# A change to a kernel

A Trainium2 kernel in Tile for eight cores. Each change is traced through the code before it is run; then its result is given, and at the end why.

## The inputs

From the reference program:

~~~python
kernel_name = 'mk_seq_postln_d1_jaxref_r4_80aa3b'
~~~

The reference program's inputs, by name, type and shape, before any split over the cores:

~~~text
L0_attn_x: bfloat16 [8, 512, 256]
L0_attn_ln1_w: bfloat16 [256]
L0_attn_ln1_b: bfloat16 [256]
L0_attn_Wqk: bfloat16 [64, 256]
L0_attn_bqk: bfloat16 [64]
L0_attn_Wv: bfloat16 [512, 256]
L0_attn_bv: bfloat16 [512]
L0_attn_Wg: bfloat16 [512, 256]
L0_attn_bg: bfloat16 [512]
L0_attn_Wo: bfloat16 [256, 512]
L0_attn_bo: bfloat16 [256]
L0_attn_ln2_w: bfloat16 [256]
L0_attn_ln2_b: bfloat16 [256]
L0_attn_gamma: bfloat16 [4, 64]
L0_attn_beta: bfloat16 [4, 64]
L0_attn_pos_emb: bfloat16 [65]
L0_ffn_Wfc_s: bfloat16 [256, 1024]
L0_ffn_bfc_s: bfloat16 [1024]
L0_ffn_Wproj_s: bfloat16 [1024, 256]
L0_ffn_bproj_s: bfloat16 [256]
L0_ffn_Wr: bfloat16 [256, 8]
L0_ffn_Wfc: bfloat16 [8, 256, 1024]
L0_ffn_bfc: bfloat16 [8, 1024]
L0_ffn_Wproj: bfloat16 [8, 1024, 256]
L0_ffn_bproj: bfloat16 [8, 256]
~~~

## The kernel

This version passes the check below. Lines that stand in the diff are not repeated here, as marked.

~~~python
import numpy as np
import ml_dtypes
import concourse.bass as bass
from concourse import mybir
AF = mybir.ActivationFunctionType
# ... lines 6 to 352 stand in the diff
~~~

## The check

Each version is built for the chip and then run in the instruction-level simulator with its race detector on. The run must end, and the outputs must be finite and agree with the reference within bounds. A version can fail by a data race, a semaphore race, a deadlock, NaN or inf, wrong values, a read of memory that it has not written, or a refusal by the build. The simulator fills memory that was never written with NaN and refuses most reads of bytes that still belong to an earlier tile. Tile gives a tile its slot at its first write; tiles of one tag take their slots in the order in which the code first writes them, while other ready work may be reordered; a deadlock over slots is found when the kernel is built.

## Change 1, to the kernel above

~~~diff
--- before.py
+++ after.py
@@ -6,347 +6,441 @@
 OP = mybir.AluOpType
 BF = mybir.dt.bfloat16
 F32 = mybir.dt.float32
+F16 = mybir.dt.float16
 U32 = mybir.dt.uint32
-U16 = mybir.dt.uint16
 I32 = mybir.dt.int32
-F16 = mybir.dt.float16
+E = mybir.EngineType
 def input_shard_spec():
     return {"L0_attn_x": (("core_a", "core_b", "hbm"), None, None)}
 def _consts():
     P = 128
+    r = np.arange(P)
     ident = np.eye(P, dtype=np.float32)
-    r = np.arange(P)
+    swap = np.where(r < 64, r, 64 + (r - 64 + 32) % 64)
+    perm = np.zeros((P, P), np.float32)
+    perm[swap, r] = 1.0
     ff = (r[:, None] % 64 == r[None, :] % 64).astype(np.float32)
     one0 = np.zeros((P, P), np.float32)
     one0[0] = 1.0
+    flip = np.zeros((P, P), np.float32)
+    flip[r, (r // 64) * 64 + 63 - r % 64] = 1.0
+    ones = np.ones((P, P), np.float32)
+    ut = (r[:, None] < r[None, :]).astype(np.float32)
     half = 32
     pos = np.arange(512, dtype=np.float32)
     inv = (np.float32(10000.0) ** (-np.arange(half, dtype=np.float32) / np.float32(half))).astype(np.float32)
     sinu = pos[:, None] * inv[None, :]
     sin, cos = np.sin(sinu).T, np.cos(sinu).T
     cs = np.concatenate([cos, cos, -sin, sin], 0)
-    flip = ident[::-1]
-    ones = np.ones((P, P), np.float32)
-    ut = (r[:, None] < r[None, :]).astype(np.float32)
-    a = np.concatenate([ident, ff, one0, cs, flip, ones, ut], 1).astype(ml_dtypes.bfloat16)
-    iota = np.broadcast_to(np.arange(1, 513, dtype=np.float16)[None], (P, 512)).copy()
-    iota8 = np.broadcast_to(np.arange(8, dtype=np.float32)[None], (P, 8))
-    q16 = (r[:, None] // 16 == np.arange(8)[None]).astype(np.float32)
-    r16 = (r[:, None] % 16 == r[None, :] % 16).astype(np.float32)
-    return a, iota, np.concatenate([iota8, q16, r16], 1).astype(np.float32)
+    a = np.concatenate([ident, perm], 1).astype(ml_dtypes.bfloat16)
+    b = np.concatenate([ff, one0, flip, cs, ones, ut], 1).astype(ml_dtypes.bfloat16)
+    iota2 = np.broadcast_to(2 * np.arange(1024)[None], (P, 1024))
+    iotat = np.broadcast_to(np.arange(512)[None], (P, 512))
+    aux = np.zeros((P, 4, 4))
+    aux[:, :, 0] = r[:, None] + 128 * np.arange(4)[None]
+    h = np.concatenate([iota2, iotat, aux.reshape(P, 16)], 1).astype(np.float16)
+    iota8 = np.broadcast_to(np.arange(8)[None], (P, 8))
+    slotid = r[:, None] + 128 * np.arange(8)[None]
+    f = np.concatenate([iota8, slotid], 1).astype(np.float32)
+    return a, b, h, f
 def kernel(tc, ins, outs):
     nc = tc.nc
     out = outs[0]
     I = {k.replace("L0_attn_", "").replace("L0_ffn_", "f_"): v for k, v in ins.items()}
     cd = [nc.inline_tensor(v, name=f"k_consts{i}") for i, v in enumerate(_consts())]
     rdram = nc.dram_tensor("k_rel", [1, 128], BF)
+    V, S, G, T = nc.vector, nc.scalar, nc.gpsimd, nc.tensor
+    def row2(ap):
+        return ap.rearrange("(r c) -> r c", c=128)
     with (
         tc.sbuf_pool(name="w", bufs=1) as wp,
         tc.sbuf_pool(name="sb", bufs=2) as sb,
-        tc.psum_pool(name="ps", bufs=2) as ps,
+        tc.psum_pool(name="ps", bufs=1) as ps,
     ):
-        x = wp.tile([128, 4, 256], BF, name="x")
+        def W(shape, dt, name):
+            return wp.tile(shape, dt, name=name)
+        def mm(shape=(128, 512), dt=F32):
+            return ps.tile(list(shape), dt, name="mm", tag="mm", bufs=4)
+        def tp(shape=(128, 1024), dt=BF):
+            return ps.tile(list(shape), dt, name="tp", tag="tp", bufs=2)
+        neghalf = W([128, 4], F32, "neghalf")
+        G.memset(neghalf[:], -0.5)
+        vec = W([128, 128], BF, "vec")
+        V.memset(vec[:], 0.0)
+        brow = W([128, 1024], BF, "brow")
+        V.memset(brow[:], 0.0)
+        pe = W([1, 65], BF, "pe")
+        nc.scalar.dma_start(out=pe[:], in_=I["pos_emb"][None, :])
+        x = W([128, 4, 256], BF, "x")
         nc.sync.dma_start(out=x[:], in_=I["x"][0].rearrange("(c p) d -> p c d", p=128))
-        cst = wp.tile([128, 1280], BF, name="cst")
-        nc.sync.dma_start(out=cst[:], in_=cd[0][:, :])
-        ident, ff, one0, cs = cst[:, 0:128], cst[:, 128:256], cst[:, 256:384], cst[:, 384:896]
-        flip, ones, ut = cst[:, 896:1024], cst[:, 1024:1152], cst[:, 1152:1280]
-        iota = wp.tile([128, 512], F16, name="iota")
-        nc.scalar.dma_start(out=iota[:], in_=cd[1][:, :])
-        cf = wp.tile([128, 144], F32, name="cf")
-        nc.scalar.dma_start(out=cf[:], in_=cd[2][:, :])
-        iota8, q16, r16 = cf[:, 0:8], cf[:, 8:16], cf[:, 16:144]
-        wqk = wp.tile([128, 256], BF, name="wqk")
-        nc.sync.dma_start(out=wqk[0:64], in_=I["Wqk"][:, :])
-        nc.sync.dma_start(out=wqk[64:96], in_=I["Wqk"][32:64])
-        nc.sync.dma_start(out=wqk[96:128], in_=I["Wqk"][0:32])
-        wv = wp.tile([128, 4, 256], BF, name="wv")
-        nc.sync.dma_start(out=wv[:], in_=I["Wv"].rearrange("(c p) d -> p c d", p=128))
-        wg = wp.tile([128, 4, 256], BF, name="wg")
-        nc.sync.dma_start(out=wg[:], in_=I["Wg"].rearrange("(c p) d -> p c d", p=128))
-        wo = wp.tile([128, 2, 512], BF, name="wo")
-        nc.sync.dma_start(out=wo[:], in_=I["Wo"].rearrange("(c p) d -> p c d", p=128))
-        vec = wp.tile([128, 128], BF, name="vec")
-        nc.vector.memset(vec[:], 0.0)
+        ca = W([128, 256], BF, "ca")
+        nc.sync.dma_start(out=ca[:], in_=cd[0][:, :])
+        ident, perm = ca[:, 0:128], ca[:, 128:256]
+        wqk = W([128, 256], BF, "wqk")
+        nc.sync.dma_start(out=wqk[:], in_=bass.AP(tensor=I["Wqk"], offset=0, ap=[[0, 2], [256, 64], [1, 256]]))
         q = nc.scalar
         q.dma_start(out=vec[96:97, 0:64], in_=I["bqk"][None, :])
         q.dma_start(out=vec[97:101, 0:64], in_=I["gamma"][:, :])
         q.dma_start(out=vec[101:105, 0:64], in_=I["beta"][:, :])
-        q.dma_start(out=vec[76:78], in_=I["ln1_w"].rearrange("(r c) -> r c", c=128))
-        q.dma_start(out=vec[78:80], in_=I["ln1_b"].rearrange("(r c) -> r c", c=128))
-        q.dma_start(out=vec[72:76], in_=I["bg"].rearrange("(r c) -> r c", c=128))
-        q.dma_start(out=vec[64:72], in_=I["f_bfc_s"].rearrange("(r c) -> r c", c=128))
+        q.dma_start(out=vec[76:78], in_=row2(I["ln1_w"]))
+        q.dma_start(out=vec[78:80], in_=row2(I["ln1_b"]))
+        q.dma_start(out=vec[72:76], in_=row2(I["bg"]))
+        wv = W([128, 4, 256], BF, "wv")
+        nc.sync.dma_start(out=wv[:], in_=I["Wv"].rearrange("(c p) d -> p c d", p=128))
+        cb = W([128, 1152], BF, "cb")
+        nc.sync.dma_start(out=cb[:], in_=cd[1][:, :])
+        ff, one0, flip, cs = cb[:, 0:128], cb[:, 128:256], cb[:, 256:384], cb[:, 384:896]
+        ones, ut = cb[:, 896:1024], cb[:, 1024:1152]
+        q.dma_start(out=brow[0:1, 0:512], in_=I["bv"][None, :])
+        wg = W([128, 4, 256], BF, "wg")
+        nc.sync.dma_start(out=wg[:], in_=I["Wg"].rearrange("(c p) d -> p c d", p=128))
+        wo = W([128, 2, 512], BF, "wo")
+        nc.sync.dma_start(out=wo[:], in_=I["Wo"].rearrange("(c p) d -> p c d", p=128))
+        rel = W([1, 128], BF, "rel")
+        V.tensor_copy(rel[:], pe[:, 32:33].to_broadcast([1, 128]))
+        V.tensor_copy(rel[:, 63:96], pe[:, 0:33])
+        V.tensor_copy(rel[:, 31:63], pe[:, 32:0:-1])
+        nc.sync.dma_start(out=rdram[0:1, 0:128], in_=rel[:, 0:128])
+        hank = W([128, 64], BF, "hank")
+        nc.sync.dma_start(out=hank[:], in_=bass.AP(tensor=rdram, offset=0, ap=[[0, 2], [1, 64], [1, 64]]))
+        q.dma_start(out=vec[64:72], in_=row2(I["f_bfc_s"]))
         q.dma_start(out=vec[0:64], in_=I["f_bfc"].rearrange("e (r c) -> (e r) c", c=128))
         q.dma_start(out=vec[80:96], in_=I["f_bproj"].rearrange("e (r c) -> (e r) c", c=128))
-        brow = wp.tile([128, 1024], BF, name="brow")
-        nc.gpsimd.memset(brow[:], 0.0)
-        q.dma_start(out=brow[0:1, 0:512], in_=I["bv"][None, :])
         q.dma_start(out=brow[0:1, 512:768], in_=I["bo"][None, :])
         q.dma_start(out=brow[0:1, 768:1024], in_=I["f_bproj_s"][None, :])
-        w2 = wp.tile([128, 256], BF, name="w2")
+        w2 = W([128, 256], BF, "w2")
         q.dma_start(out=w2[:], in_=I["ln2_w"][None, :].to_broadcast([128, 256]))
-        b2 = wp.tile([128, 256], BF, name="b2")
+        b2 = W([128, 256], BF, "b2")
         q.dma_start(out=b2[:], in_=I["ln2_b"][None, :].to_broadcast([128, 256]))
-        wr = wp.tile([128, 2, 8], BF, name="wr")
+        wr = W([128, 2, 8], BF, "wr")
         q.dma_start(out=wr[:], in_=I["f_Wr"].rearrange("(c p) e -> p c e", p=128))
-        pe = wp.tile([1, 65], BF, name="pe")
-        q.dma_start(out=pe[:], in_=I["pos_emb"][None, :])
-        rel = wp.tile([1, 128], BF, name="rel")
-        g = nc.gpsimd
-        g.tensor_copy(rel[:], pe[:, 32:33].to_broadcast([1, 128]))
-        g.tensor_copy(rel[:, 63:96], pe[:, 0:33])
-        hank = wp.tile([128, 128], BF, name="hank")
-        nc.gpsimd.memset(hank[:], -1e30)
-        g.tensor_copy(rel[:, 31:63], pe[:, 32:0:-1])
-        nc.sync.dma_start(out=rdram[0:1, 0:128], in_=rel[:, 0:128])
-        for h in range(2):
-            nc.sync.dma_start(
-                out=hank[64 * h : 64 * h + 64, 64 - 64 * h : 128 - 64 * h],
-                in_=bass.AP(tensor=rdram, offset=0, ap=[[1, 64], [1, 64]]),
-            )
+        ch = W([128, 1552], F16, "ch")
+        q.dma_start(out=ch[:], in_=cd[2][:, :])
+        iota2, iotat, aux = ch[:, 0:1024], ch[:, 1024:1536], ch[:, 1536:1552].rearrange("p (c a) -> p c a", c=4)
+        cf = W([128, 16], F32, "cf")
+        q.dma_start(out=cf[:], in_=cd[3][:, :])
+        iota8, slotid = cf[:, 0:8], cf[:, 8:16]
         wfc, wpj = [], []
         srcs = [(I["f_Wfc_s"], I["f_Wproj_s"])] + [(I["f_Wfc"][e], I["f_Wproj"][e]) for e in range(8)]
         for e in range(9):
-            a = wp.tile([128, 2, 1024], BF, name=f"wfc{e}")
+            a = W([128, 2, 1024], BF, f"wfc{e}")
             nc.sync.dma_start(out=a[:], in_=srcs[e][0].rearrange("(c p) h -> p c h", p=128))
-            b = wp.tile([128, 8, 256], BF, name=f"wpj{e}")
+            b = W([128, 8, 256], BF, f"wpj{e}")
             nc.sync.dma_start(out=b[:], in_=srcs[e][1].rearrange("(c p) h -> p c h", p=128))
             wfc.append(a)
             wpj.append(b)
-        yT = wp.tile([128, 4096, 2], BF, name="yT")
-        nc.gpsimd.memset(yT[:], 0.0)
-        neghalf = wp.tile([128, 4], F32, name="neghalf")
-        nc.gpsimd.memset(neghalf[:], -0.5)
-        def ln_stats(srcs):
-            st = sb.tile([128, 4, 6], F32, name="st")
-            mv = sb.tile([128, 4, 2], F32, name="mv")
+        big = W([128, 8, 1024], BF, "big")
+        vg = W([128, 8, 512], BF, "vg")
+        xga = W([128, 2, 1536], BF, "xga")
+        G.memset(xga[:, :, 1024:1536], 0.0)
+        yTa = W([128, 2, 1536], BF, "yTa")
+        yte = [W([128, 2, 512], BF, f"yte{i}") for i in range(3)]
+        for t in yte:
+            G.memset(t[:], 0.0)
+        def ln_stats(c, src, st, mv):
+            V.bn_stats(st[:, c, :], src)
+            V.bn_aggr(mv[:, c, :], st[:, c, :])
+        def rstd(mv, cs_):
+            n = cs_.stop - cs_.start
+            ve = sb.tile([128, n], F32, name="ve")
+            V.tensor_scalar(ve[:], mv[:, cs_, 1], 1e-5, None, OP.add)
+            rs = sb.tile([128, n], F32, name="rs", bufs=4)
+            G.tensor_tensor(rs[:], ve[:], neghalf[:, 0:n], OP.pow)
+            return rs
+        def transp(dst, blocks, idn=None, eng=None):
+            t = tp()
+            for n, b in enumerate(blocks):
+                T.transpose(t[:, 128 * n : 128 * n + 128], b, ident if idn is None else idn)
+            (eng or V.tensor_copy)(dst, t[:, : 128 * len(blocks)])
+        def flat(t):
+            return t[:].rearrange("p a b -> p (a b)")
+        st = W([128, 4, 6], F32, "st1")
+        mv = W([128, 4, 2], F32, "mv1")
+        xn = W([128, 4, 256], BF, "xn")
+        for c in range(4):
+            ln_stats(c, x[:, c, :], st, mv)
+        rs = rstd(mv, slice(0, 4))
+        for c in range(4):
+            V.tensor_scalar(xn[:, c, :], x[:, c, :], mv[:, c, 0:1], rs[:, c : c + 1], OP.subtract, OP.mult)
+        wqkT = W([128, 2, 128], BF, "wqkT")
+        transp(flat(wqkT), [wqk[:, 128 * k : 128 * k + 128] for k in range(2)], perm, S.copy)
+        V.tensor_copy(vec[96:105, 64:96], vec[96:105, 32:64])
+        V.tensor_copy(vec[96:105, 96:128], vec[96:105, 0:32])
+        cols = W([128, 128], F32, "cols")
+        transp(cols[:], [vec[:]], None, S.copy)
+        wvT = W([128, 2, 512], BF, "wvT")
+        transp(flat(wvT), [wv[:, j, 128 * k : 128 * k + 128] for k in range(2) for j in range(4)], None, S.copy)
+        xT = W([128, 2, 512], BF, "xT")
+        for k in range(2):
+            t = tp((128, 512))
             for c in range(4):
-                nc.vector.bn_stats(st[:, c, :], srcs[c])
-                nc.vector.bn_aggr(mv[:, c, :], st[:, c, :])
-            ve = sb.tile([128, 4], F32, name="ve")
-            nc.vector.tensor_scalar(ve[:], mv[:, :, 1], 1e-5, None, OP.add)
-            rs = sb.tile([128, 4], F32, name="rs")
-            nc.gpsimd.tensor_tensor(rs[:], ve[:], neghalf[:], OP.pow)
-            return mv, rs
-        def transp(dst, blocks):
-            t = ps.tile([128, 1024], BF, name="tp")
-            for n, b in enumerate(blocks):
-                nc.tensor.transpose(t[:, 128 * n : 128 * n + 128], b, ident)
-            nc.vector.tensor_copy(dst, t[:, : 128 * len(blocks)])
-        nc.vector.tensor_copy(vec[96:105, 64:96], vec[96:105, 32:64])
-        nc.vector.tensor_copy(vec[96:105, 96:128], vec[96:105, 0:32])
-        bias = wp.tile([128, 128], F32, name="bias")
-        bp = ps.tile([128, 128], F32, name="mm")
-        nc.tensor.matmul(bp[:], flip, hank[:], start=True, stop=True)
-        nc.vector.tensor_copy(bias[:], bp[:])
-        cols = wp.tile([128, 128], F32, name="cols")
-        transp(cols[:], [vec[:]])
-        wqkT = wp.tile([128, 2, 128], BF, name="wqkT")
-        transp(wqkT[:].rearrange("p a b -> p (a b)"), [wqk[:, 128 * k : 128 * k + 128] for k in range(2)])
-        wvT = wp.tile([128, 2, 512], BF, name="wvT")
-        transp(wvT[:].rearrange("p a b -> p (a b)"), [wv[:, j, 128 * k : 128 * k + 128] for k in range(2) for j in range(4)])
-        wgT = wp.tile([128, 2, 512], BF, name="wgT")
-        transp(wgT[:].rearrange("p a b -> p (a b)"), [wg[:, j, 128 * k : 128 * k + 128] for k in range(2) for j in range(4)])
-        woT = wp.tile([128, 4, 256], BF, name="woT")
-        transp(woT[:].rearrange("p a b -> p (a b)"), [wo[:, j, 128 * k : 128 * k + 128] for k in range(4) for j in range(2)])
-        mv, rs = ln_stats([x[:, c, :] for c in range(4)])
-        xn = wp.tile([128, 4, 256], BF, name="xn")
-        for c in range(4):
-            nc.vector.tensor_scalar(xn[:, c, :], x[:, c, :], mv[:, c, 0:1], rs[:, c : c + 1], OP.subtract, OP.mult)
-        xT = wp.tile([128, 2, 512], BF, name="xT")
-        t = ps.tile([128, 1024], BF, name="tp")
+                T.transpose(t[:, 128 * c : 128 * c + 128], xn[:, c, 128 * k : 128 * k + 128], ident)
+            V.tensor_scalar(xT[:, k, :], t[:], cols[:, 76 + k : 77 + k], cols[:, 78 + k : 79 + k], OP.mult, OP.add)
+        wgT = W([128, 2, 512], BF, "wgT")
+        transp(flat(wgT), [wg[:, j, 128 * k : 128 * k + 128] for k in range(2) for j in range(4)], None, S.copy)
+        u_ps = mm()
         for k in range(2):
+            T.matmul(u_ps[:], wqkT[:, k, :], xT[:, k, :], start=k == 0, stop=k == 1)
+        u = W([128, 512], BF, "u")
+        S.activation(u[:], u_ps[:], AF.Silu, bias=cols[:, 96:97])
+        TT = {}
+        for h in (2, 0, 3, 1):
+            tt = W([128, 512], BF, f"T{h}")
+            V.tensor_scalar(tt[:], u[:], cols[:, 97 + h : 98 + h], cols[:, 101 + h : 102 + h], OP.mult, OP.add)
+            V.tensor_tensor(tt[:], tt[:], cs, OP.mult)
+            TT[h] = tt
+        Tqq, Tlq, Tqk, Tlk = (TT[h] for h in range(4))
+        v = vg[:, 0:4, :]
+        for c in range(4):
+            p = mm()
+            for k in range(2):
+                T.matmul(p[:], xT[:, k, 128 * c : 128 * c + 128], wvT[:, k, :], start=k == 0, stop=False)
+            T.matmul(p[:], one0, brow[:, 0:512], start=False, stop=True)
+            S.activation(v[:, c, :], p[:], AF.Silu)
+        bias = W([128, 128], F32, "bias")
+        V.memset(bias[:], -1e30)
+        bp = mm((128, 64))
+        T.matmul(bp[:], flip, hank[:], start=True, stop=True)
+        V.tensor_copy(bias[0:64, 0:64], bp[0:64])
+        V.tensor_copy(bias[64:128, 64:128], bp[64:128])
+        kf = W([128, 512], BF, "kf")
+        p = mm()
+        T.matmul(p[:], ff, Tqk[:], start=True, stop=True)
+        V.tensor_copy(kf[:], p[:])
+        p = mm()
+        for c in range(4):
+            s_ = slice(128 * c, 128 * c + 128)
+            T.matmul(p[:, s_], kf[:, s_], Tqq[:, s_], start=True, stop=True)
+        z = W([128, 4, 128], F32, "z")
+        V.scalar_tensor_tensor(z[:], p[:].rearrange("p (a b) -> p a b", a=4), 1.0 / 64, bias[:, None, :].to_broadcast([128, 4, 128]), OP.mult, OP.add)
+        at = W([128, 4, 128], BF, "at")
+        V.scalar_tensor_tensor(at[:], z[:], 0.0, z[:], OP.max, OP.mult)
+        gT = vg[:, 4:8, :]
+        for j in range(4):
+            p = mm()
+            for k in range(2):
+                T.matmul(p[:], wgT[:, k, 128 * j : 128 * j + 128], xT[:, k, :], start=k == 0, stop=k == 1)
+            S.activation(gT[:, j, :], p[:], AF.Silu, bias=cols[:, 72 + j : 73 + j])
+        lk = W([128, 4, 128], BF, "lk")
+        p = mm()
+        for c in range(4):
+            s_ = slice(128 * c, 128 * c + 128)
+            T.matmul(p[:, s_], Tlk[:, s_], ff, start=True, stop=True)
+        V.tensor_copy(flat(lk), p[:])
+        p = mm()
+        for c in range(4):
+            T.matmul(p[:], lk[:, c, :], v[:, c, :], start=c == 0, stop=c == 3)
+        kv = W([128, 512], BF, "kv")
+        V.tensor_scalar(kv[:], p[:], 1.0 / 512, None, OP.mult)
+        woT = W([128, 4, 256], BF, "woT")
+        transp(flat(woT), [wo[:, j, 128 * k : 128 * k + 128] for k in range(4) for j in range(2)])
+        xb = W([128, 4, 256], F32, "xb")
+        G.tensor_tensor(xb[:], x[:], b2[:, None, :].to_broadcast([128, 4, 256]), OP.add)
+        gd = W([128, 4, 512], BF, "gd")
+        for j in range(4):
+            p = mm()
+            T.matmul(p[:], kv[:, 128 * j : 128 * j + 128], Tlq[:], start=True, stop=False)
             for c in range(4):
-                nc.tensor.transpose(t[:, 512 * k + 128 * c : 512 * k + 128 * c + 128], xn[:, c, 128 * k : 128 * k + 128], ident)
-            nc.vector.tensor_scalar(xT[:, k, :], t[:, 512 * k : 512 * k + 512], cols[:, 76 + k : 77 + k], cols[:, 78 + k : 79 + k], OP.mult, OP.add)
-        u_ps = ps.tile([128, 512], F32, name="mm")
+                T.matmul(p[:, 128 * c : 128 * c + 128], v[:, c, 128 * j : 128 * j + 128], at[:, c, :], start=False, stop=c == 3)
+            V.tensor_tensor(gd[:, j, :], p[:], gT[:, j, :], OP.mult)
+        x2 = W([128, 4, 256], BF, "x2")
+        x2T = W([128, 2, 512], BF, "x2T")
+        y1 = W([128, 4, 256], F32, "y1")
+        st2, mv2 = W([128, 4, 6], F32, "st2"), W([128, 4, 2], F32, "mv2")
+        st3, mv3 = W([128, 4, 6], F32, "st3"), W([128, 4, 2], F32, "mv3")
+        for h in range(2):
+            ao = mm((128, 2, 256))
+            cc = slice(2 * h, 2 * h + 2)
+            for i in range(2):
+                c = 2 * h + i
+                for j in range(4):
+                    T.matmul(ao[:, i, :], gd[:, j, 128 * c : 128 * c + 128], woT[:, j, :], start=j == 0, stop=False)
+                T.matmul(ao[:, i, :], one0, brow[:, 512:768], start=False, stop=True)
+                ln_stats(c, ao[:, i, :], st2, mv2)
+            rs = rstd(mv2, cc)
+            for i in range(2):
+                V.tensor_scalar(y1[:, 2 * h + i, :], ao[:, i, :], mv2[:, 2 * h + i, 0:1], rs[:, i : i + 1], OP.subtract, OP.mult)
+            V.tensor_tensor(y1[:, cc, :], y1[:, cc, :], w2[:, None, :].to_broadcast([128, 2, 256]), OP.mult)
+            V.tensor_tensor(y1[:, cc, :], y1[:, cc, :], xb[:, cc, :], OP.add)
+            for i in range(2):
+                ln_stats(2 * h + i, y1[:, 2 * h + i, :], st3, mv3)
+            rs = rstd(mv3, cc)
+            for i in range(2):
+                c = 2 * h + i
+                V.tensor_scalar(x2[:, c, :], y1[:, c, :], mv3[:, c, 0:1], rs[:, i : i + 1], OP.subtract, OP.mult)
+            t = tp((128, 2, 256))
+            for k in range(2):
+                for i in range(2):
+                    T.transpose(t[:, k, 128 * i : 128 * i + 128], x2[:, 2 * h + i, 128 * k : 128 * k + 128], ident)
+            S.copy(x2T[:, :, 256 * h : 256 * h + 256], t[:])
+        lg_ps = mm((128, 4, 8))
+        for c in range(4):
+            for k in range(2):
+                T.matmul(lg_ps[:, c, :], x2T[:, k, 128 * c : 128 * c + 128], wr[:, k, :], start=k == 0, stop=k == 1)
+        lg = W([128, 4, 8], F32, "lg")
+        V.tensor_copy(lg[:], lg_ps[:])
+        mx = W([128, 4, 8], F32, "mx")
+        mi = W([128, 4, 8], U32, "mi")
+        for c in range(4):
+            V.max(mx[:, c, :], lg[:, c, :])
+        for c in range(4):
+            V.max_index(mi[:, c, :], mx[:, c, :], lg[:, c, :])
+        ef = W([128, 4, 2], F32, "ef")
+        V.tensor_copy(ef[:], mi[:, :, 0:2])
+        i8 = iota8[:, None, :].to_broadcast([128, 4, 8])
+        e1, e2 = (ef[:, :, i : i + 1].to_broadcast([128, 4, 8]) for i in range(2))
+        m1, m2, k1, k2 = (W([128, 4, 8], F32, n) for n in ("m1", "m2", "k1", "k2"))
+        V.tensor_tensor(m1[:], i8, e1, OP.is_equal)
+        V.tensor_tensor(m2[:], i8, e2, OP.is_equal)
+        V.tensor_tensor(k1[:], i8, e1, OP.is_gt)
+        V.tensor_tensor(k2[:], i8, e2, OP.is_gt)
+        sel = W([128, 4, 2, 8], BF, "sel")
+        V.tensor_tensor(sel[:, :, 0, :], m1[:], m2[:], OP.add)
+        V.tensor_tensor(sel[:, :, 1, :], k1[:], k2[:], OP.add)
+        d = W([128, 4], F32, "d")
+        V.tensor_tensor(d[:], mx[:, :, 0], mx[:, :, 1], OP.subtract)
+        th = W([128, 4], F32, "th")
+        S.activation(th[:], d[:], AF.Tanh, scale=0.5)
+        rk = mm((128, 6, 8))
+        for c in range(4):
+            for c2 in range(4):
+                T.matmul(rk[:, c, :], ones, sel[:, c2, 1, :], start=c2 == 0, stop=False)
+            for c2 in range(c):
+                T.matmul(rk[:, c, :], ones, sel[:, c2, 0, :], start=False, stop=False)
+            T.matmul(rk[:, c, :], ut, sel[:, c, 0, :], start=False, stop=True)
+        for c in range(4):
+            T.matmul(rk[:, 4:6, :], ones, sel[:, c], start=c == 0, stop=c == 3)
+        cnt = W([1, 16], I32, "cnt")
+        V.tensor_scalar(cnt[:, 0:8], rk[0:1, 4, :], 1.0, None, OP.max)
+        V.tensor_copy(cnt[:, 8:16], rk[0:1, 5, :])
+        tmp = W([128, 4, 2, 8], F32, "tmp")
+        V.tensor_tensor(tmp[:, :, 0, :], m1[:], rk[:, 0:4, :], OP.mult)
+        V.tensor_tensor(tmp[:, :, 1, :], m2[:], rk[:, 0:4, :], OP.mult)
+        sl = W([128, 4, 2], F32, "sl")
+        V.tensor_reduce(sl[:], tmp[:], axis=mybir.AxisListType.X, op=OP.add)
+        sl2 = W([128, 4, 2], F32, "sl2")
+        V.tensor_scalar(sl2[:], sl[:], 2.0, None, OP.mult)
+        ssum, sdif = W([128, 4], F32, "ssum"), W([128, 4], F32, "sdif")
+        V.tensor_tensor(ssum[:], sl[:, :, 0], sl[:, :, 1], OP.add)
+        V.tensor_tensor(sdif[:], sl[:, :, 0], sl[:, :, 1], OP.subtract)
+        V.scalar_tensor_tensor(sdif[:], sdif[:], -1.0, sdif[:], OP.mult, OP.max)
+        V.tensor_copy(aux[:, :, 1], sl[:, :, 0])
+        V.tensor_copy(aux[:, :, 2], th[:])
+        V.tensor_scalar(aux[:, :, 3], th[:], -0.5, 0.5, OP.mult, OP.add)
+        Pm = big[:, 4:8, :].bitcast(F16)
+        for c in range(4):
+            a = sb.tile([128, 1024], F16, name="pa")
+            if c == 3:
+                G.tensor_scalar(a[:], iota2, ssum[:, c : c + 1], 0.0, OP.subtract, OP.abs_max)
+                G.tensor_scalar(Pm[:, c, :], a[:], sdif[:, c : c + 1], None, OP.is_equal)
+            else:
+                V.tensor_scalar(a[:], iota2, sl2[:, c, 0:1], None, OP.is_equal)
+                V.tensor_scalar(Pm[:, c, :], iota2, sl2[:, c, 1:2], None, OP.is_equal)
+                V.tensor_tensor(Pm[:, c, :], Pm[:, c, :], a[:], OP.add)
+        acc = ps.tile([128, 4, 256], F32, name="acc", bufs=1)
+        for h in range(2):
+            T.matmul(acc[:, 2 * h : 2 * h + 2, :], one0, brow[:, None, 768:1024].to_broadcast([128, 2, 256]), start=True, stop=False, skip_group_check=True)
+        hs = big[:, 0:4, :].rearrange("p a (b f) -> p (a b) f", f=512)
+        for j in range(8):
+            p = mm()
+            for k in range(2):
+                T.matmul(p[:], wfc[0][:, k, 128 * j : 128 * j + 128], x2T[:, k, :], start=k == 0, stop=k == 1)
+            S.activation(hs[:, j, :], p[:], AF.Gelu_apprx_tanh, bias=cols[:, 64 + j : 65 + j])
+        for c in range(4):
+            for j in range(8):
+                T.matmul(acc[:, c, :], hs[:, j, 128 * c : 128 * c + 128], wpj[0][:, j, :], start=False, stop=False, skip_group_check=True)
+            for k in range(2):
+                T.matmul(acc[:, c, 128 * k : 128 * k + 128], x2T[:, k, 128 * c : 128 * c + 128], ident, start=False, stop=False, skip_group_check=True)
         for k in range(2):
-            nc.tensor.matmul(u_ps[:], wqkT[:, k, :], xT[:, k, :], start=k == 0, stop=k == 1)
-        u = wp.tile([128, 512], BF, name="u")
-        nc.scalar.activation(u[:], u_ps[:], AF.Silu, bias=cols[:, 96:97])
-        T = []
-        for h in (2, 3, 0, 1):
-            tt = wp.tile([128, 512], BF, name=f"T{h}")
-            nc.vector.tensor_scalar(tt[:], u[:], cols[:, 97 + h : 98 + h], cols[:, 101 + h : 102 + h], OP.mult, OP.add)
-            nc.vector.tensor_tensor(tt[:], tt[:], cs, OP.mult)
-            T.append(tt)
-        Tqk, Tlk, Tqq, Tlq = T
-        v = wp.tile([128, 4, 512], BF, name="v")
-        for c in range(4):
-            p = ps.tile([128, 512], F32, name="mm")
-            for k in range(2):
-                nc.tensor.matmul(p[:], xT[:, k, 128 * c : 128 * c + 128], wvT[:, k, :], start=k == 0, stop=False)
-            nc.tensor.matmul(p[:], one0, brow[:, 0:512], start=False, stop=True)
-            nc.scalar.activation(v[:, c, :], p[:], AF.Silu)
-        gT = wp.tile([128, 4, 512], BF, name="gT")
-        for j in range(4):
-            p = ps.tile([128, 512], F32, name="mm")
-            for k in range(2):
-                nc.tensor.matmul(p[:], wgT[:, k, 128 * j : 128 * j + 128], xT[:, k, :], start=k == 0, stop=k == 1)
-            nc.scalar.activation(gT[:, j, :], p[:], AF.Silu, bias=cols[:, 72 + j : 73 + j])
-        kf = wp.tile([128, 512], BF, name="kf")
-        p = ps.tile([128, 512], F32, name="mm")
-        nc.tensor.matmul(p[:], ff, Tqk[:], start=True, stop=True)
-        nc.vector.tensor_copy(kf[:], p[:])
-        lk = wp.tile([128, 4, 128], BF, name="lk")
-        p = ps.tile([128, 512], F32, name="mm")
-        for c in range(4):
-            nc.tensor.matmul(p[:, 128 * c : 128 * c + 128], Tlk[:, 128 * c : 128 * c + 128], ff, start=True, stop=True)
-        nc.vector.tensor_copy(lk[:].rearrange("p a b -> p (a b)"), p[:])
-        p = ps.tile([128, 512], F32, name="mm")
-        for c in range(4):
-            nc.tensor.matmul(p[:, 128 * c : 128 * c + 128], kf[:, 128 * c : 128 * c + 128], Tqq[:, 128 * c : 128 * c + 128], start=True, stop=True)
-        z = wp.tile([128, 4, 128], F32, name="z")
-        nc.vector.scalar_tensor_tensor(z[:], p[:].rearrange("p (a b) -> p a b", a=4), 1.0 / 64, bias[:, None, :].to_broadcast([128, 4, 128]), OP.mult, OP.add)
-        at = wp.tile([128, 4, 128], BF, name="at")
-        nc.vector.scalar_tensor_tensor(at[:], z[:], 0.0, z[:], OP.max, OP.mult)
-        p = ps.tile([128, 512], F32, name="mm")
-        for c in range(4):
-            nc.tensor.matmul(p[:], lk[:, c, :], v[:, c, :], start=c == 0, stop=c == 3)
-        kv = wp.tile([128, 512], BF, name="kv")
-        nc.vector.tensor_scalar(kv[:], p[:], 1.0 / 512, None, OP.mult)
-        gd = wp.tile([128, 4, 512], BF, name="gd")
-        for j in range(4):
-            p = ps.tile([128, 512], F32, name="mm")
-            nc.tensor.matmul(p[:], kv[:, 128 * j : 128 * j + 128], Tlq[:], start=True, stop=False)
+            for s in range(2):
+                p = mm()
+                for c in range(4):
+                    T.matmul(p[:], x2[:, c, 128 * k : 128 * k + 128], Pm[:, c, 512 * s : 512 * s + 512], start=c == 0, stop=c == 3)
+                V.tensor_copy(xga[:, k, 512 * s : 512 * s + 512], p[:])
+        ax_ps = mm((128, 8, 4))
+        for b in range(8):
             for c in range(4):
-                nc.tensor.matmul(p[:, 128 * c : 128 * c + 128], v[:, c, 128 * j : 128 * j + 128], at[:, c, :], start=False, stop=c == 3)
-            nc.vector.tensor_tensor(gd[:, j, :], p[:], gT[:, j, :], OP.mult)
-        ao = ps.tile([128, 4, 256], F32, name="ao", bufs=1)
-        for c in range(4):
-            for j in range(4):
-                nc.tensor.matmul(ao[:, c, :], gd[:, j, 128 * c : 128 * c + 128], woT[:, j, :], start=j == 0, stop=False)
-            nc.tensor.matmul(ao[:, c, :], one0, brow[:, 512:768], start=False, stop=True)
-        xb = wp.tile([128, 4, 256], F32, name="xb")
-        nc.gpsimd.tensor_tensor(xb[:], x[:], b2[:, None, :].to_broadcast([128, 4, 256]), OP.add)
-        mv, rs = ln_stats([ao[:, c, :] for c in range(4)])
-        y1 = wp.tile([128, 4, 256], F32, name="y1")
-        for c in range(4):
-            nc.vector.tensor_scalar(y1[:, c, :], ao[:, c, :], mv[:, c, 0:1], rs[:, c : c + 1], OP.subtract, OP.mult)
-        nc.vector.tensor_tensor(y1[:], y1[:], w2[:, None, :].to_broadcast([128, 4, 256]), OP.mult)
-        nc.vector.tensor_tensor(y1[:], y1[:], xb[:], OP.add)
-        mv, rs = ln_stats([y1[:, c, :] for c in range(4)])
-        x2 = wp.tile([128, 4, 256], BF, name="x2")
-        for c in range(4):
-            nc.vector.tensor_scalar(x2[:, c, :], y1[:, c, :], mv[:, c, 0:1], rs[:, c : c + 1], OP.subtract, OP.mult)
-        x2T = wp.tile([128, 2, 512], BF, name="x2T")
-        transp(x2T[:].rearrange("p a b -> p (a b)"), [x2[:, c, 128 * k : 128 * k + 128] for k in range(2) for c in range(4)])
-        lg_ps = ps.tile([128, 4, 8], F32, name="mm")
-        for c in range(4):
-            for k in range(2):
-                nc.tensor.matmul(lg_ps[:, c, :], x2T[:, k, 128 * c : 128 * c + 128], wr[:, k, :], start=k == 0, stop=k == 1)
-        lg = wp.tile([128, 4, 8], F32, name="lg")
-        nc.vector.tensor_copy(lg[:], lg_ps[:])
-        mx = wp.tile([128, 4, 8], F32, name="mx")
-        mi = wp.tile([128, 4, 8], U32, name="mi")
-        for c in range(4):
-            nc.vector.max(mx[:, c, :], lg[:, c, :])
-            nc.vector.max_index(mi[:, c, :], mx[:, c, :], lg[:, c, :])
-        ef = wp.tile([128, 4, 2], F32, name="ef")
-        nc.vector.tensor_copy(ef[:], mi[:, :, 0:2])
-        m1 = wp.tile([128, 4, 8], F32, name="m1")
-        m2 = wp.tile([128, 4, 8], F32, name="m2")
-        i8 = iota8[:, None, :].to_broadcast([128, 4, 8])
-        nc.vector.tensor_tensor(m1[:], i8, ef[:, :, 0:1].to_broadcast([128, 4, 8]), OP.is_equal)
-        nc.vector.tensor_tensor(m2[:], i8, ef[:, :, 1:2].to_broadcast([128, 4, 8]), OP.is_equal)
-        sel = wp.tile([128, 4, 8], BF, name="sel")
-        nc.vector.tensor_tensor(sel[:], m1[:], m2[:], OP.add)
-        d = wp.tile([128, 4], F32, name="d")
-        nc.vector.tensor_tensor(d[:], mx[:, :, 0], mx[:, :, 1], OP.subtract)
-        th = wp.tile([128, 4], F32, name="th")
-        nc.scalar.activation(th[:], d[:], AF.Tanh, scale=0.5)
-        g1 = wp.tile([128, 4], F32, name="g1")
-        nc.vector.tensor_scalar(g1[:], th[:], 0.5, 0.5, OP.mult, OP.add)
-        g2 = wp.tile([128, 4], F32, name="g2")
-        nc.vector.tensor_scalar(g2[:], th[:], -0.5, 0.5, OP.mult, OP.add)
-        rk = ps.tile([128, 5, 8], F32, name="mm")
-        for c in range(4):
-            for c2 in range(c):
-                nc.tensor.matmul(rk[:, c, :], ones, sel[:, c2, :], start=c2 == 0, stop=False)
-            nc.tensor.matmul(rk[:, c, :], ut, sel[:, c, :], start=c == 0, stop=True)
-        for c in range(4):
-            nc.tensor.matmul(rk[:, 4, :], ones, sel[:, c, :], start=c == 0, stop=c == 3)
-        cnt = wp.tile([1, 8], I32, name="cnt")
-        nc.vector.tensor_scalar(cnt[:], rk[0:1, 4, :], 1.0, None, OP.max)
-        pos = wp.tile([128, 4, 8], F32, name="pos")
-        nc.vector.scalar_tensor_tensor(pos[:], rk[:, 0:4, :], 1.0, sel[:], OP.add, OP.mult)
-        sl = wp.tile([128, 4, 2], F32, name="sl")
-        tmp = wp.tile([128, 2, 4, 8], F32, name="tmp")
-        nc.vector.tensor_tensor(tmp[:, 0], m1[:], pos[:], OP.mult)
-        nc.vector.tensor_tensor(tmp[:, 1], m2[:], pos[:], OP.mult)
-        nc.vector.tensor_reduce(sl[:].rearrange("p c t -> p t c"), tmp[:], axis=mybir.AxisListType.X, op=OP.add)
-        nc.vector.scalar_tensor_tensor(sl[:], ef[:], 512.0, sl[:], OP.mult, OP.add)
-        srhs = wp.tile([128, 2, 4, 8], F32, name="srhs")
-        for t in range(2):
-            nc.vector.tensor_tensor(srhs[:, t], q16[:, None, :].to_broadcast([128, 4, 8]), sl[:, :, t : t + 1].to_broadcast([128, 4, 8]), OP.mult)
-        ix_ps = ps.tile([128, 64], F32, name="mm")
-        nc.tensor.matmul(ix_ps[:], r16, srhs[:].rearrange("p t c q -> p (t c q)"), start=True, stop=True)
-        ix = wp.tile([128, 2, 34], U16, name="ix")
-        nc.vector.memset(ix[:], 0)
-        nc.vector.tensor_scalar(ix[:, :, 0:32], ix_ps[:].rearrange("p (t i) -> p t i", t=2), 2.0, -2.0, OP.mult, OP.add)
-        def shared():
+                T.matmul(ax_ps[:, b, :], Pm[:, c, 128 * b : 128 * b + 128], aux[:, c, :], start=c == 0, stop=c == 3)
+        ax = W([128, 8, 4], F32, "ax")
+        V.tensor_copy(ax[:], ax_ps[:])
+        gt = W([128, 8], F32, "gt")
+        V.tensor_tensor(gt[:], ax[:, :, 1], slotid, OP.is_equal)
+        V.tensor_tensor(gt[:], gt[:], ax[:, :, 2], OP.mult)
+        V.tensor_tensor(gt[:], gt[:], ax[:, :, 3], OP.add)
+        Gm = vg
+        why = "counts of at most 512 tokens, clamped to at least 1 on the device"
+        vals = []
+        for h in range(2):
+            _, vv = nc.values_load_multi_w_load_instructions(cnt[0:1, 4 * h : 4 * h + 4], engines=(E.PE, E.Activation, E.DVE), min_val=1, max_val=512, skip_runtime_bounds_check_because=why)
+            vals += list(vv)
+        why = "sums of the counts of at most 1024 pairs"
+        offs = []
+        for h in range(2):
+            _, vv = nc.values_load_multi_w_load_instructions(cnt[0:1, 8 + 4 * h : 12 + 4 * h], engines=(E.Pool, E.DVE), min_val=0, max_val=1024, skip_runtime_bounds_check_because=why)
+            offs += list(vv)
+        for e in range(8):
+            for eng in (T, S, V):
+                eng.move_shape([eng.shape_register(e)], [[(1, vals[e])]])
+        tc.no_sync_barrier()
+        xge, hTs = [None] * 8, [None] * 8
+        def fetch(e):
+            if e == 0:
+                xge[e] = xga
+                return
+            t = sb.tile([128, 2, 512], BF, name="xge", bufs=3)
+            (V if e == 1 else G).tensor_copy(t[:], xga[:, :, bass.ds(offs[e], 512)])
+            xge[e] = t
+        def fc(e):
+            pr, ar = T.shape_register(e), S.shape_register(e)
             hT = sb.tile([128, 8, 512], BF, name="hT")
             for j in range(8):
-                p = ps.tile([128, 512], F32, name="mm")
+                p = mm()
                 for k in range(2):
-                    nc.tensor.matmul(p[:], wfc[0][:, k, 128 * j : 128 * j + 128], x2T[:, k, :], start=k == 0, stop=k == 1)
-                nc.scalar.activation(hT[:, j, :], p[:], AF.Gelu_apprx_tanh, bias=cols[:, 64 + j : 65 + j])
-            so = ps.tile([128, 4, 256], F32, name="ao", bufs=1)
-            for c in range(4):
+                    T.matmul(p[:].shape_from_register(pr), wfc[1 + e][:, k, 128 * j : 128 * j + 128], xge[e][:, k, 0:512].shape_from_register(pr), start=k == 0, stop=k == 1)
+                S.activation(hT[:, j, :].shape_from_register(ar), p[:].shape_from_register(ar), AF.Gelu_apprx_tanh, bias=cols[:, 8 * e + j : 8 * e + j + 1])
+            hTs[e] = hT
+        def proj(e):
+            pr, dr = T.shape_register(e), V.shape_register(e)
+            dst = yTa if e == 0 else yte[e % 3]
+            for k in range(2):
+                p = tp((128, 512), F32)
                 for j in range(8):
-                    nc.tensor.matmul(so[:, c, :], hT[:, j, 128 * c : 128 * c + 128], wpj[0][:, j, :], start=j == 0, stop=False)
-                nc.tensor.matmul(so[:, c, :], one0, brow[:, 768:1024], start=False, stop=True)
-            acc = wp.tile([128, 4, 256], F32, name="acc")
-            nc.vector.tensor_tensor(acc[:].rearrange("p a b -> p (a b)"), so[:].rearrange("p a b -> p (a b)"), x2[:].rearrange("p a b -> p (a b)"), OP.add)
-            return acc
-        acc = shared()
-        E = mybir.EngineType
-        why = "a count of at most 512 tokens, clamped to at least 1 on the device"
-        vals = [nc.values_load(cnt[0:1, e : e + 1], engines=(E.PE, E.Activation, E.DVE), min_val=1, max_val=512, skip_runtime_bounds_check_because=why) for e in range(8)]
-        for e in range(8):
-            nc.tensor.move_shape([nc.tensor.shape_register(e)], [[(1, vals[e])]])
-            nc.scalar.move_shape([nc.scalar.shape_register(e)], [[(1, vals[e])]])
-            nc.vector.move_shape([nc.vector.shape_register(3 * e + i) for i in range(3)], [[(1, vals[e])], [(1, vals[e]), (512, 2)], [(2, vals[e])]])
-        tc.no_sync_barrier()
-        for e in range(8):
-            pr, ar = nc.tensor.shape_register(e), nc.scalar.shape_register(e)
-            dr, dr2, drs = (nc.vector.shape_register(3 * e + i) for i in range(3))
-            oh = sb.tile([128, 4, 512], BF, name="oh")
-            for c in range(4):
-                nc.vector.tensor_scalar(oh[:, c, :].shape_from_register(dr), iota[:].shape_from_register(dr), pos[:, c, e : e + 1], None, OP.is_equal)
-            xg = sb.tile([128, 2, 512], BF, name="xg")
-            xp = ps.tile([128, 2, 512], F32, name="xp", bufs=1)
-            for k in range(2):
-                for c in range(4):
-                    nc.tensor.matmul(xp[:, k, :].shape_from_register(pr), x2[:, c, 128 * k : 128 * k + 128], oh[:, c, :].shape_from_register(pr), start=c == 0, stop=c == 3)
-            nc.vector.tensor_copy(xg[:].shape_from_register(dr2), xp[:].shape_from_register(dr2))
-            hT = sb.tile([128, 8, 512], BF, name="hT")
-            for j in range(8):
-                p = ps.tile([128, 512], F32, name="mm")
+                    T.matmul(p[:].shape_from_register(pr), wpj[1 + e][:, j, 128 * k : 128 * k + 128], hTs[e][:, j, :].shape_from_register(pr), start=j == 0, stop=j == 7)
+                V.tensor_scalar(dst[:, k, 0:512].shape_from_register(dr), p[:].shape_from_register(dr), cols[:, 80 + 2 * e + k : 81 + 2 * e + k], None, OP.add)
+            if e > 0:
+                (V if e == 7 else G).tensor_copy(yTa[:, :, bass.ds(offs[e], 512)], dst[:])
+        fetch(0)
+        fetch(1)
+        fc(0)
+        for e in range(1, 8):
+            if e + 1 < 8:
+                fetch(e + 1)
+            fc(e)
+            proj(e - 1)
+            G.tensor_scalar(Gm[:, e - 1, :], iotat, ax[:, e - 1, 0:1], gt[:, e - 1 : e], OP.is_equal, OP.mult)
+        V.tensor_scalar(Gm[:, 7, :], iotat, ax[:, 7, 0:1], gt[:, 7:8], OP.is_equal, OP.mult)
+        proj(7)
+        y = W([128, 8, 256], BF, "y")
+        for b in range(4):
+            t = mm((128, 512), BF)
+            for i in range(2):
                 for k in range(2):
-                    nc.tensor.matmul(p[:].shape_from_register(pr), wfc[1 + e][:, k, 128 * j : 128 * j + 128], xg[:, k, :].shape_from_register(pr), start=k == 0, stop=k == 1)
-                nc.scalar.activation(hT[:, j, :].shape_from_register(ar), p[:].shape_from_register(ar), AF.Gelu_apprx_tanh, bias=cols[:, 8 * e + j : 8 * e + j + 1])
-            for k in range(2):
-                p = ps.tile([128, 512], F32, name="mm")
-                for j in range(8):
-                    nc.tensor.matmul(p[:].shape_from_register(pr), wpj[1 + e][:, j, 128 * k : 128 * k + 128], hT[:, j, :].shape_from_register(pr), start=j == 0, stop=j == 7)
-                nc.vector.tensor_scalar(yT[:, 512 * e : 512 * e + 512, k].shape_from_register(drs), p[:].shape_from_register(dr), cols[:, 80 + 2 * e + k : 81 + 2 * e + k], None, OP.add)
-        for t in range(2):
-            R = sb.tile([128, 512, 2], BF, name="R")
-            nc.gpsimd.indirect_copy(R[:], yT[:], ix[:, t, :], i_know_this_is_slow=True)
-            for c in range(4):
-                q_ps = ps.tile([128, 256], BF, name="tp")
-                for k in range(2):
-                    nc.tensor.transpose(q_ps[:, 128 * k : 128 * k + 128], R[:, 128 * c : 128 * c + 128, k], ident)
-                nc.vector.scalar_tensor_tensor(acc[:, c, :], q_ps[:], (g1, g2)[t][:, c : c + 1], acc[:, c, :], OP.mult, OP.add)
-        mv, rs = ln_stats([acc[:, c, :] for c in range(4)])
-        mine = wp.tile([128, 4, 256], BF, name="mine")
-        for c in range(4):
-            nc.vector.tensor_scalar(mine[:, c, :], acc[:, c, :], mv[:, c, 0:1], rs[:, c : c + 1], OP.subtract, OP.mult)
-        every = wp.tile([128, 8, 1024], BF, name="every")
+                    s_ = 256 * b + 128 * i
+                    T.transpose(t[:, 256 * i + 128 * k : 256 * i + 128 * k + 128], yTa[:, k, s_ : s_ + 128], ident)
+            (S.copy if b % 2 else V.tensor_copy)(y[:, 2 * b : 2 * b + 2, :].rearrange("p a b -> p (a b)"), t[:])
+        mine = W([128, 4, 256], BF, "mine")
+        st4, mv4 = W([128, 4, 6], F32, "st4"), W([128, 4, 2], F32, "mv4")
+        for c in range(4):
+            for b in range(8):
+                T.matmul(acc[:, c, :], Gm[:, b, 128 * c : 128 * c + 128], y[:, b, :], start=False, stop=b == 7, skip_group_check=True)
+            ln_stats(c, acc[:, c, :], st4, mv4)
+        rs = rstd(mv4, slice(0, 4))
+        for c in range(4):
+            V.tensor_scalar(mine[:, c, :], acc[:, c, :], mv4[:, c, 0:1], rs[:, c : c + 1], OP.subtract, OP.mult)
+        every = big
         with tc.collective(replica_groups=[list(range(8))], shared_outs=[every[:]], sems=1) as cc:
             (recv,) = cc.sems
-            inc = cc.remote_dma_broadcast_einops(every[:], mine[:].rearrange("p a b -> p (a b)"), remote_sem=recv, repeat="R p f -> S p R f")
+            cc.remote_dma_broadcast_einops(every[:], mine[:].rearrange("p a b -> p (a b)"), remote_sem=recv, repeat="R p f -> S p R f")
             cc.wait_inc(recv, 16, acquire=[every[:]])
         for r in range(8):
-            nc.sync.dma_start(out=out[r].rearrange("(c p) d -> p c d", p=128), in_=every[:, r, :].rearrange("p (c d) -> p c d", c=4))
+            (nc.sync if r % 2 else nc.scalar).dma_start(out=out[r].rearrange("(c p) d -> p c d", p=128), in_=every[:, r, :].rearrange("p (c d) -> p c d", c=4))
~~~

### Trace

1. Hunk by hunk.
 - Constants: `perm`, a block-wise `flip`, `iota2`, `iotat`, `aux`, `slotid`; four tensors instead of three.
 - Loads: `wqk` and `hank` each by one DMA with a leading `[0, 2]` dim; `hank` shrinks to 64 columns.
 - PSUM pool: `mm` bufs=4, `tp` bufs=2, `acc` bufs=1; `ao` and `xp` go.
 - Buffers: `big` (hs, Pm, every), `vg` (v, gT, then Gm), `xga`, `yTa`, three `yte`. `yT` and `indirect_copy` go.
 - Routing: `sel` gains a greater-than half, slots become global 0..1023, `aux` columns carry gates.
 - Expert loop: gather by `bass.ds(offs[e], 512)`, scatter into `yTa`, combine by matmul with `Gm` into `acc`.

2. Constants against slices. `cb` is 3·128 + 512 + 2·128 = 1152 columns, in the order ff, one0, flip, cs, ones, ut, as sliced. `ch` is 1024 + 512 + 16 = 1552; `cf` is 16. The largest F16 value is 2046, and F16 holds integers to 2048 exactly.

3. `wqk` and `perm`. The duplicated DMA gives row 64+i = Wqk[i]. The Trainium skill (TensorE) gives a transpose as `in.T @ identity`, so column n takes row swap[n]. n=64 takes row 96 = Wqk[32]; n=96 takes row 64 = Wqk[0]. The old three DMAs gave the same. The source is [2,64,256] and the destination [128,256], with equal element counts; whether the builder accepts the differing rank, and I["Wqk"] as `tensor=`, is not shown. This stays a residual build risk.

4. Bias. hank[64h+p, j] = rel[p+j]. The block flip gives bp[m, j] = rel[63−m%64+j]. The old form gave m=0 from hank row 127, rel[63+j]: equal. Off-diagonal blocks hold `V.memset(bias[:], -1e30)`, and both copies keep their partitions.

5. PSUM space. `mm` 4 banks + `tp` 2 + `acc` 4·256·4 = 4096 B = 2 banks: 8 exactly. Every `mm` and `tp` shape is at most 2048 B.

6. SBUF in bytes per partition, padded to 32. Early loads and constants 18624; eighteen expert weights 73728, making 92352. big 16384, vg 8192, xga 6144, yTa 6144, yte 6144: 135360. st1, mv1, xn 2176; wqkT, cols, wvT, xT, wgT 7168; u and four T 5120; bias, kf, z, at 4608: 154432. lk, kv, woT, xb, gd 12288; x2, x2T, y1 8192: 174912. Statistics and routing smalls 1984; y, mine, st4, mv4 6272: 183168. Pool `sb`: hT 16384, xge 6144, pa 4096, ve and rs 192: 26816. Total 209984, against about 208 KiB. It fits by about 2,800.

7. Slots. `rk[:, c, :]` sums `sel[...,1,:]` over all four chunks (the count of choices with a lower expert), then earlier chunks of `sel[...,0,:]`, then strict `ut`. That is offset plus zero-based rank. c=0 starts with c2=0 and stops at `ut`; c=3 adds three earlier chunks. Each start clears bits over the bank, but earlier groups are closed by then, and only bits are cleared, not data. `rk[:, 4:6, :]` then gives counts and exclusive offsets.

8. One-hot. Chunks 0 to 2 add two equality masks. Chunk 3: |2s − (s1+s2)| == |s1−s2| holds exactly at s=s1 and s=s2, and s1≠s2 because the experts differ. With 512 tokens and two choices each, all 1024 slots have exactly one token. GpSimd touches only SBUF here, so its PSUM ban is respected.

9. Operand dtypes. `x2` BF with `Pm` F16 in one matmul: is the mix refused? The Trainium skill does not say. Both are 2-byte operands and the product with 1.0 is exact, so values hold; legality is a residual risk.

10. Gates. ax0 = token, ax1 = s1, ax2 = th, ax3 = 0.5 − 0.5·th. If s1 equals `slotid`, gt = 0.5 + 0.5·th = g1; otherwise g2. These match the removed `g1` and `g2`. `Gm` row = (iotat == token)·gt, laid out [slot, token] as lhsT.

11. `acc` group. One start per bank h, with `brow` broadcast; the shared MLP, x2 through `ident`, and the combine all use start=False. The first write covers all 512 columns, so all bits are set and later writes add. No other start enters these two banks. The PSUM page warns of a second first_mm in a bank; there is none. `ln_stats(c)` reads while c+1 is due in the same bank; Tile serializes same-bank accesses within a tensor.

12. `xga` bounds and fill. Columns 0:1024 come from four copies and 1024:1536 from the memset. offs ≤ 1024, so a 512 window ends at 1536 at most.

13. `yTa` is never memset: is a column read unwritten? proj(0) writes vals[0] ≥ count0 columns. e=1 writes 512 from offs[1] = count0, so no hole. Each later window starts at or before the end of the last. e=7 starts at 1024 − count7 ≥ 512 and reaches at least 1024. Transposes read 0:1024 only. With count0=0, the single junk column 0 is overwritten. Stale tails of `yte` are finite, and window e+1 covers window e's tail, provided the copies land in order. They overlap in `yTa[:, :, bass.ds(...)]`, so Tile's WAW tracking orders the G copies and the final V copy.

14. Rotation. xge: fetch(4) at e=3 takes the slot of e=1, read by fc(1) at trip 1. hT: fc(2) reuses h0 only after proj(0), written in trip 1, before it. At the last trip fc(7) follows proj(5). yte[1] at e=4 waits on the G copy of e=1. No slot wait points forward. `hT` and PSUM `p` are read at the same register count with which they are written.

15. Reuse of `vg` and `big`. Gm overwrites v and gT after gd read them, a tracked WAR. `every = big`: could a peer's broadcast land on hs or Pm while this core still reads them? The buffer is named in `shared_outs=[every[:]]`, and a collective has ready signals its peers wait for; the views come from the same tile, so that signal depends on the earlier readers.

16. Registers. vals go to PE, Activation and DVE, the engines that use move_shape; offs go to Pool and DVE, the engines that use `bass.ds`. V handles e=1 fetch and e=7 scatter, G the rest: every consumer has a load. The inside of `values_load_multi_w_load_instructions` is not shown.

17. Weighing. No arithmetic, coverage, space or ordering fault was found. The remaining risk is builder acceptance: DMA rank, the raw AP, mixed F16/BF. The riskiest new access is the read of uninitialised `yTa`, closed by the 512-wide windows of `yTa[:, :, bass.ds(offs[e], 512)]` reaching at least column 1024. The forecast is a pass.

Verdict before the run: it passes the check (chance of passing: 70 in 100).

### Result

The version was refused by the build.

~~~text
AssertionError: tensor_scalar on nc.gpsimd: op0=subtract and op1=abs_max must each be one of bypass, add, subtract, mult, max, min, is_equal, is_gt, is_ge, is_le, is_lt, the Pool engine's TENSOR_SCALAR op set (neuron-cc: NCC_IXCG966 "Instruction engine check failed (Pool)"; a bit-vector op pair is a Vector-engine-only form there, NCC_IBIR766). not_equal and the bit-vector ops run on nc.vector.tensor_scalar; divide, pow, mod and abs_max on neither engine's tensor_scalar
~~~

## Trying a fix

The message refuses a Pool `tensor_scalar` whose ops are `subtract` and `abs_max`. The change added one such call, `G.tensor_scalar(a[:], iota2, ssum[:, c : c + 1], 0.0, OP.subtract, OP.abs_max)`, traced when `c == 3`. Step 8 checked its arithmetic and its SBUF operands but not the op set. `subtract` is in the printed list; `abs_max` is not, and the message excludes it from the Vector engine's `tensor_scalar` too, so moving the line to `V` would not help. The other Pool `tensor_scalar` calls use `is_equal` and `mult`, both listed. A repair can give chunk 3 its two-slot mask with listed ops while keeping that chunk on Pool. The two equality masks and their sum, as in chunks 0 to 2, do so; `ssum` and `sdif` then have no reader and go.

~~~diff
--- before.py
+++ after.py
@@ -321,8 +321,4 @@
         sl2 = W([128, 4, 2], F32, "sl2")
         V.tensor_scalar(sl2[:], sl[:], 2.0, None, OP.mult)
-        ssum, sdif = W([128, 4], F32, "ssum"), W([128, 4], F32, "sdif")
-        V.tensor_tensor(ssum[:], sl[:, :, 0], sl[:, :, 1], OP.add)
-        V.tensor_tensor(sdif[:], sl[:, :, 0], sl[:, :, 1], OP.subtract)
-        V.scalar_tensor_tensor(sdif[:], sdif[:], -1.0, sdif[:], OP.mult, OP.max)
         V.tensor_copy(aux[:, :, 1], sl[:, :, 0])
         V.tensor_copy(aux[:, :, 2], th[:])
@@ -332,6 +328,7 @@
             a = sb.tile([128, 1024], F16, name="pa")
             if c == 3:
-                G.tensor_scalar(a[:], iota2, ssum[:, c : c + 1], 0.0, OP.subtract, OP.abs_max)
-                G.tensor_scalar(Pm[:, c, :], a[:], sdif[:, c : c + 1], None, OP.is_equal)
+                G.tensor_scalar(a[:], iota2, sl2[:, c, 0:1], None, OP.is_equal)
+                G.tensor_scalar(Pm[:, c, :], iota2, sl2[:, c, 1:2], None, OP.is_equal)
+                G.tensor_tensor(Pm[:, c, :], Pm[:, c, :], a[:], OP.add)
             else:
                 V.tensor_scalar(a[:], iota2, sl2[:, c, 0:1], None, OP.is_equal)
~~~

Chunk 3 now uses only `is_equal` and `add`, on SBUF operands that Pool can reach. The masks compare even integers up to 2046, exact in F16, and the two slots of a token differ, so every sum is 0 or 1. Space falls by the two dropped tiles. The build stopped before the matmuls that mix BF `x2` with F16 `Pm`, the `bass.ds` copies and the register shapes, any of which may hide a second refusal. Chance of passing: 66 in 100.

The patched version passed the check.

The run confirms that the abs_max call was the only fault the check met: the build accepts the rest, and the outputs agree with the reference (the patched version was not run on a chip). The patch cures the fault and adds no order. It gives up the absolute-difference form of chunk 3, with `ssum` and `sdif`, for three Pool instructions in place of two. No other printed line needs mending.

## Why change 1 failed

The rule is the builder's and comes from the message: the Pool engine's tensor_scalar takes a closed set of ALU ops, and both ops of an instruction have to be in it. Nothing protected these lines before the change because the earlier kernel had no Pool tensor_scalar at all. It built its masks with `nc.vector.tensor_scalar` and `OP.is_equal`, and its Pool arithmetic was `tensor_tensor`, where `OP.pow` is accepted.

On a chip. The build refuses this version, so no program exists and nothing reaches a chip.

The trace in hindsight. Step 8 went wrong. It closed legality with "GpSimd touches only SBUF here, so its PSUM ban is respected". Memory legality was checked; that the engine has the op for that instruction was assumed. The printed code gave a cue: this is its only `abs_max`, while the absolute value for `sdif` is built a few lines earlier as `OP.mult, OP.max` through scalar_tensor_tensor.

Step 17 did place the remaining risk in builder acceptance, but named the DMA rank, the raw AP and the F16/BF matmul instead. The patched version keeps all three and passed.

To carry over. When a change moves arithmetic to another engine, check each ALU op of each added instruction against that engine's op set for that instruction, apart from operands and memory. For tensor_scalar on the Pool engine the builder takes only the list in this message, and abs_max runs on neither the Pool engine's nor the Vector engine's tensor_scalar.
